# A change to a kernel

A Trainium2 kernel in raw Bass. Each change is traced through the code before it is run; then its result is given, and at the end why.

## The inputs

From the reference program:

~~~python
kernel_name = 'mk_cond_seq_d4_seqx_r4_44f69a'
~~~

The reference program's inputs, by name, type and shape:

~~~text
x: float32 [16, 256, 256]
cond_1024: float32 [16, 256]
L0_cond_wq: float32 [256, 256]
L0_cond_wk: float32 [64, 256]
L0_cond_wv: float32 [64, 256]
L0_cond_wo: float32 [256, 256]
L0_cond_w1: float32 [1024, 256]
L0_cond_b1: float32 [1024]
L0_cond_w2: float32 [256, 1024]
L0_cond_b2: float32 [256]
L0_cond_wc: float32 [1536, 256]
L0_cond_bc: float32 [1536]
L1_cond_Wqkv: float32 [256, 768]
L1_cond_Wproj: float32 [256, 256]
L1_cond_bproj: float32 [256]
L1_cond_W1: float32 [256, 1024]
L1_cond_b1: float32 [1024]
L1_cond_W2: float32 [1024, 256]
L1_cond_b2: float32 [256]
L1_cond_g1: float32 [256]
L1_cond_be1: float32 [256]
L1_cond_g2: float32 [256]
L1_cond_be2: float32 [256]
L1_cond_Wada: float32 [256, 1536]
L1_cond_bada: float32 [1536]
L2_cond_Wqkv: float32 [256, 768]
L2_cond_bqkv: float32 [768]
L2_cond_Wproj: float32 [256, 256]
L2_cond_bproj: float32 [256]
L2_cond_W1: float32 [256, 1024]
L2_cond_b1: float32 [1024]
L2_cond_W2: float32 [1024, 256]
L2_cond_b2: float32 [256]
L2_cond_Wt: float32 [256, 1536]
L2_cond_bt: float32 [1536]
L2_cond_g1: float32 [256]
L2_cond_be1: float32 [256]
L2_cond_g2: float32 [256]
L2_cond_be2: float32 [256]
L3_cond_g1: float32 [256]
L3_cond_g2: float32 [256]
L3_cond_w_qkv: float32 [256, 768]
L3_cond_b_qkv: float32 [768]
L3_cond_w_ao: float32 [256, 256]
L3_cond_b_ao: float32 [256]
L3_cond_w_fc: float32 [256, 2048]
L3_cond_b_fc: float32 [2048]
L3_cond_w_fo: float32 [1024, 256]
L3_cond_b_fo: float32 [256]
L3_cond_w_t1: float32 [256, 512]
L3_cond_b_t1: float32 [512]
L3_cond_w_t2: float32 [256, 1024]
L3_cond_b_t2: float32 [1024]
~~~

## The kernel

This version passes the check below. Parts that the changes do not touch are left out, as marked.

~~~python
import numpy as np
import concourse.bass as bass
from concourse import mybir
from contextlib import ExitStack
F32 = mybir.dt.float32
F32R = mybir.dt.float32r
BF16 = mybir.dt.bfloat16
ALU = mybir.AluOpType
ACT = mybir.ActivationFunctionType
AX = mybir.AxisListType
P = 128
NL = 4
NSEQ = 16
T = 256
D = 256
H = 16
HD = D // H
DFF = 1024
NT = T // P
KD = D // P
NJ = DFF // P
HB = H // 2
STK = 48
ROWS = 64
# ... lines 25 to 27 left out
NTILE = NL * NSEQ
SCALE = HD ** -0.5
MASKED = -1.0e30
EPS = (1e-5, 1e-5, 1e-5, float(np.finfo(np.float32).eps))
CAUSAL, ROPE = 1, 3
QKV_BIAS = (False, False, True, True)
WQ_COLS = (3 * D, 3 * D, 3 * D, 5 * D)
W1_COLS = (DFF, DFF, DFF, 2 * DFF)
V_SC1, V_SH1, V_SC2, V_SH2, V_G1, V_BE1, V_G2, V_BE2, V_BQ, V_BK, V_BV, V_BQR, V_BKR = range(0, 26, 2)
V_B1 = 26
V_T1 = 42
# ... lines 39 to 46 stand in the diff
SPLIT_AT = (12, 13)
def build(nc, a, out):
    ctx = ExitStack()
    with ctx:
        def sb(name, shape, dt=F32):
            return ctx.enter_context(nc.sbuf_tensor(name, shape, dt))
        def sem(name):
            return ctx.enter_context(nc.semaphore(name))
        X = sb("X", [P, NSEQ, NT, D])
        IDENT = sb("IDENT", [P, P])
        IDENTB = sb("IDENTB", [P, P], BF16)
        MASK = sb("MASK", [P, 2, NT, P], BF16)
        ROT = sb("ROT", [P, 2, T])
        VEC = sb("VEC", [P, NL, NVEC])
        COND = sb("COND", [P, NL, 8, NSEQ])
        HALF = sb("HALF", [P, NT])
        WQ = [[sb(f"WQ{p}{x}", [P, KD, max(WQ_COLS[p::2])], F32R) for x in "hl"] for p in range(2)]
        WO = [sb(f"WO{x}", [P, KD, D], F32R) for x in "hl"]
        XQ = sb("XQ", [P, NT, D])
        TOK = sb("TOK", [P, NT, D])
        ST1, ST2 = sb("ST1", [P, NT, 6]), sb("ST2", [P, NT, 6])
# ... lines 68 to 74 stand in the diff
        H2 = [sb(f"H2{x}", [P, KD, T], F32R) for x in "hl"]
        QHL = sb("QHL", [P, 2, KD, T], F32R)
        KHL = sb("KHL", [P, 2, KD, T], F32R)
        QS = sb("QS", [P, HB, T], F32R)
# ... lines 79 to 85 stand in the diff
        G = sb("G", [P, RING, T])
        GH = [sb(f"GH{x}", [P, RING, T], F32R) for x in "hl"]
        GA = sb("GA", [P, 2, D])
        GM = sb("GM", [P, 2, D])
        B = ctx.enter_context(nc.psum_tensor("B", [P, 8, 512], F32))
        def bank(n, parts=2):
            return B[:, n, :].rearrange("p (a b) -> p a b", a=parts)
        sp_x = [sem(f"sp_x{half}") for half in range(2)]
        sp_const, sp_cw, sp_gs = sem("sp_const"), [sem(f"sp_cw{l}") for l in range(NL)], sem("sp_gs")
        sp_raw = [sem(f"sp_raw{i}") for i in range(RAWS)]
        sp_ga, sp_gm, sp_out = (sem("sp_" + x) for x in ("ga", "gm", "out"))
        sp_stk, sp_mt = [[sem(f"sp_{x}{half}") for half in range(2)] for x in ("stk", "mt")]
        pe_h1, pe_q, pe_k, pe_v, pe_s, pe_mt, pe_st, pe_pv, pe_ot1, pe_ot2, pe_wo, pe_h2, pe_up, pe_dn = (
            sem("pe_" + x) for x in ("h1", "q", "k", "v", "s", "mt", "st", "pv", "ot1", "ot2", "wo", "h2", "up", "dn"))
        ac_h1, ac_v, ac_mt, ac_exp, ac_o, ac_ot, ac_h2, ac_g, ac_w = (
            sem("ac_" + x) for x in ("h1", "v", "mt", "exp", "o", "ot", "h2", "g", "w"))
        dv_st1, dv_mv1, dv_xn1, dv_st2, dv_mv2, dv_xn2, dv_h1, dv_h2, dv_qh, dv_q, dv_kh, dv_k = (
            sem("dv_" + x) for x in ("st1", "mv1", "xn1", "st2", "mv2", "xn2", "h1", "h2", "qh", "q", "kh", "k"))
        dv_max, dv_rz, dv_on, dv_ot, dv_wo, dv_dn, dv_gh, dv_g, dv_rot, dv_rot2 = (
            sem("dv_" + x) for x in ("max", "rz", "on", "ot", "wo", "dn", "gh", "g", "rot", "rot2"))
        po_t1, po_rs1, po_t2, po_rs2, po_h1, po_h2, po_gl, po_xb1, po_x1, po_xb2, po_x2, po_w, po_init = (
# ... lines 107 to 112 left out
        g_scr = nc.dram_tensor("gate_scratch", [NL - 1, NSEQ, 4, D], F32, kind="Internal").ap()
# ... lines 114 to 138 left out
        def load_raw(sp, ns):
            for n in ns:
                if n >= RAWS:
                    wait_low(sp, n - RAWS)
                l, what, k, c = order[n]
                src = a[f"w{what}{l}"].rearrange("(k p) n -> p k n", p=P)
                sp.dma_start(raw_view(n), src[:, k, c]).then_inc(sp_raw[n % RAWS], 16)
        def split_hi(ac, n):
            ac.wait_ge(sp_raw[n % RAWS], 16 * (n // RAWS + 1))
            nc.scalar.activation(hi_lo(n)[0], raw_view(n), ACT.Copy).then_inc(ac_w, 1)
        def split_lo(eng, tensor_tensor, s_lo, l, what):
            for n in numbers(l, what):
                eng.wait_ge(ac_w, n + 1)
                hi, lo = hi_lo(n)
                tensor_tensor(lo, raw_view(n), hi.bitcast(F32), ALU.subtract).then_inc(s_lo, 1)
        with ExitStack() as early:
            def esb(name, shape, dt=F32):
                return early.enter_context(nc.sbuf_tensor(name, shape, dt))
# ... lines 157 to 173 left out
            def _(sp):
                x_in = a["x"].rearrange("s (t p) d -> p s t d", p=P)
                sp.dma_start(CT[:], a["c_t"]).then_inc(sp_cw[0], 16)
                sp.dma_start(VEC[:], a["vec"]).then_inc(sp_cw[0], 16)
                for l in range(3):
                    sp.dma_start(CW[l][:], a[f"cw{l}"].rearrange("(k p) n -> p k n", p=P)).then_inc(sp_cw[l], 16)
                    sp.dma_start(RB[l], a["rows"][l].partition_broadcast(NSEQ)).then_inc(sp_cw[l], 16)
                    if l == 0:
                        sp.dma_start(X[:, 0:8], x_in[:, 0:8]).then_inc(sp_x[0], 16)
                sp.dma_start(CT1, a["cw_t1"].rearrange("(k p) n -> p k n", p=P)).then_inc(sp_cw[ROPE], 16)
                sp.dma_start(CT2, a["cw_t2"].rearrange("(k p) n -> p k n", p=P)).then_inc(sp_cw[ROPE], 16)
                load_raw(sp, numbers(0, "q") + numbers(0, "o"))
                sp.dma_start(IDENT[:], a["ident"]).then_inc(sp_const, 16)
                sp.dma_start(ROT[:], a["rot"]).then_inc(sp_const, 16)
                sp.dma_start(MASK[:], a["mask"]).then_inc(sp_const, 16)
                sp.dma_start(IDENTB[:], a["ident_b"]).then_inc(sp_const, 16)
                sp.wait_ge(vr, 6)
                sp.dma_start(g_scr.rearrange("l s r d -> s l r d"), GR).then_inc(sp_gs, 16)
                sp.wait_ge(pm, NL)
                sp.dma_start(X[:, 8:16], x_in[:, 8:16]).then_inc(sp_x[1], 16)
                sp.wait_ge(sp_gs, 16)
                sp.wait_ge(sp_x[0], 16)
                sp.wait_ge(sp_const, 64)
            @block.gpsimd
            def _(po):
                nc.gpsimd.memset(HALF[:], -0.5).then_inc(po_init, 1)
                nc.gpsimd.memset(QS[:].bitcast(F32), 0.0).then_inc(po_init, 1)
# ... lines 201 to 204 left out
                po.wait_ge(po_init, 4)
                nc.gpsimd.memset(V[:, :, :, HD:HD + 1], 1.0).then_inc(po_init, 1)
                po.wait_ge(po_init, 5)
            @block.scalar
            def _(ac):
                ac.wait_ge(sp_cw[0], 16 * 4)
# ... lines 211 to 213 left out
                ac.wait_ge(pt, 1)
                for k in range(KD):
                    nc.scalar.activation(SLU[:, k, :], t1tile[:, KD + k, :], ACT.Silu,
                                         bias=VEC[:, ROPE, V_T1 + KD + k:V_T1 + KD + k + 1]).then_inc(ct, 1)
# ... lines 218 to 248 left out
            def _(dv):
# ... lines 250 to 255 left out
                for l in range(NL):
                    if l == ROPE:
                        dv.wait_ge(ct, KD)
                        for k in range(KD):
                            nc.vector.scalar_tensor_tensor(Z3[:, k, :], t1tile[:, k, :], VEC[:, ROPE, V_T1 + k:V_T1 + k + 1],
                                                           SLU[:, k, :], ALU.add, ALU.mult).then_inc(vz, 1)
                    else:
# ... lines 263 to 267 left out
                        for r in range(2):
                            nc.vector.tensor_tensor(GR[:, l, 2 * r + 1, :], GR[:, l, 2 * r, :], RB[l][:, 2 * r + 1, :],
                                                    ALU.mult).then_inc(vr, 1)
# ... lines 271 to 286 left out
        class Step:
            def __init__(self, t, layer):
                fixed = isinstance(t, int)
                self.first = fixed and t == -2
                def stage(tile):
                    there = not fixed or 0 <= tile < NTILE
                    l = tile // NSEQ if fixed else layer
                    before = max(0, min(tile, NTILE)) if fixed else tile
# ... lines 295 to 316 left out
        def at_least(eng, s, value):
            if not isinstance(value, int) or value > 0:
                eng.wait_ge(s, value)
        def apart(eng):
            eng.nop(nofuse=True)
        def hidden_hi(eng, s, j):
            if s.lm == ROPE:
                eng.wait_ge(dv_gh, NJ * (s.m - NSEQ * ROPE) + j + 1)
            else:
                eng.wait_ge(ac_g, NJ * s.m + j + 1)
        def last_user(banks, h):
            return max((g for g in range(h) if banks[g] == banks[h]), default=None)
# ... lines 329 to 344 left out
        def _(pe):
# ... lines 346 to 356 left out
                n = numbers(l, what)[-1]
                pe.wait_ge(ac_w, n + 1)
                wait_low(pe, n)
            def body(s):
                def mask(transposed, n):
                    dst = B[:, n, :].rearrange("p (b c) -> p b c", b=4)[:, 0:4:3, :]
# ... lines 363 to 382 stand in the diff
                            last = nc.tensor.matmul(bank(banks[h])[:, i, :], QS[b:b + STK, p, i * P:(i + 1) * P],
                                                    KS[b:b + STK, p, :], start=(i == 0 or s.la != CAUSAL),
                                                    stop=(s.la != CAUSAL), skip_group_check=(s.la == CAUSAL))
                            if s.la != CAUSAL and i == NT - 1:
                                last.then_inc(pe_s, 1)
                    if s.la == CAUSAL:
                        for h in (2 * p, 2 * p + 1):
                            mask(0, banks[h]).then_inc(pe_s, 1)
                def up(j):
                    m, dst = s.m, bank(3 - j % 2)
                    if j == 0:
                        weights(s.lm, "1")
                        pe.wait_ge(dv_h2, m + 1)
                        pe.wait_ge(po_h2, m + 1)
# ... lines 397 to 400 left out
                    elif s.lm == ROPE:
                        pe.wait_ge(dv_g, NJ * (m - NSEQ * ROPE) + j - 1)
                    else:
                        pe.wait_ge(ac_g, NJ * m + j - 1)
# ... lines 405 to 408 left out
                def down(j, tiles=range(NT)):
# ... lines 410 to 415 left out
                    pe.wait_ge(po_gl, NJ * m + j + 1)
# ... lines 417 to 421 left out
                    if i == NT - 1:
                        last.then_inc(pe_dn, 1)
# ... lines 424 to 436 left out
                def outputs_to_features():
                    pe.wait_ge(dv_on, 2 * s.r + 2)
                    to_features(bank(6), TOK).then_inc(pe_ot2, 1)
                def output_projection():
                    weights(s.lr, "o")
                    pe.wait_ge(ac_ot, s.r + 1)
                    pe.wait_ge(dv_ot, s.r + 1)
                    for i in range(NT):
                        for k in range(KD):
                            last = product(bank(0)[:, i, :], [x[:, k, i * P:(i + 1) * P] for x in H1],
                                           [w[:, k, :] for w in WO], k == 0, k == KD - 1)
                    last.then_inc(pe_wo, 1)
                def norm_1():
                    pe.wait_ge(dv_xn1, s.q + 1)
                    at_least(pe, dv_q, s.nq)
                    at_least(pe, dv_on, 2 * s.r_done)
# ... lines 453 to 458 stand in the diff
                scored = s.a is not None
                def query(f):
                    if s.q is None:
                        return
                    if f == 0:
                        weights(s.lq, "q")
                        pe.wait_ge(dv_h1, s.q + 1)
                        pe.wait_ge(po_h1, s.q + 1)
                        if rope:
                            at_least(pe, dv_wo, s.r_done)
# ... lines 469 to 471 left out
                    if f == KD - 1:
                        last.then_inc(pe_q, 1)
                def key(f):
                    if s.q is None:
                        return
                    if f == 0:
                        if s.m is not None:
                            if s.lm == ROPE:
                                pe.wait_ge(dv_g, NJ * (s.m - NSEQ * ROPE) + NJ)
                            else:
                                pe.wait_ge(ac_g, NJ * s.m + NJ)
# ... lines 483 to 485 left out
                    if rope:
                        last = project(bank(2)[:, f, :], cols(wq, 4 * D + f * P), H1)
                    if f == KD - 1:
                        last.then_inc(pe_k, 1)
                def values(i):
                    if s.q is None:
                        return
                    if rope and i == 0:
                        pe.wait_ge(dv_k, s.q + 1)
                    for k in range(KD):
                        last = product(bank(2)[:, i, :], [x[:, k, i * P:(i + 1) * P] for x in H1],
# ... lines 497 to 519 stand in the diff
                            at_least(pe, dv_k, s.q_done)
                    for k in range(NT):
                        for half in range(2):
                            h, b = 2 * p + half, ROWS * half
                            last = nc.tensor.matmul(bank(banks[h])[:, k, :], KS[b:b + ROWS, p, k * P:(k + 1) * P],
                                                    QS[b:b + ROWS, p, :], start=(k == 0 or s.la != CAUSAL),
                                                    stop=(s.la != CAUSAL), skip_group_check=(s.la == CAUSAL))
                            if s.la != CAUSAL and k == NT - 1:
                                last.then_inc(pe_st, 1)
                    if s.la == CAUSAL:
                        for h in (2 * p, 2 * p + 1):
                            mask(1, banks[h]).then_inc(pe_st, 1)
                def outputs(g):
                    a_ = s.a
# ... lines 534 to 540 stand in the diff
                        c = slice(k * P if s.la == CAUSAL else 0, T)
                        for j in range(4):
                            h = 4 * g + j
                            last = nc.tensor.matmul(bank(6 + g // 2)[32 * j:32 * j + 32, g % 2, c],
                                                    V[:, k, h, :], PR[:, h % PRING, k, c],
                                                    start=(k == 0), stop=(k == NT - 1))
# ... lines 547 to 576 left out
                down_if(4)
                scores_if(2)
                up_if(7)
                if s.q is not None:
                    norm_1()
                scores_if(3)
# ... lines 583 to 588 stand in the diff
                scores_if(6)
                key(0)
# ... lines 591 to 601 stand in the diff
                        if p >= 3 and p % 2 == 1 and p < HP - 1:
                            outputs((p - 3) // 2)
                        if rope and p in (5, 6):
                            values(p - 5)
                    for g in (2, 3):
                        outputs(g)
# ... lines 608 to 614 left out
        def _(ac):
            def table(function):
                nc.scalar.activation(SPARE[:], HALF[:, 0:1], function).then_inc(ac_table, 1)
            def cond(s, layer, sequence, c):
                return COND[:, layer, c, seq(sequence)]
            def body(s):
# ... lines 621 to 625 left out
                for j in range(NJ) if s.m is not None else ():
                    m = s.m
                    ac.wait_ge(pe_up, NJ * m + j + 1)
# ... lines 629 to 631 left out
                    if s.lm == ROPE:
                        nc.scalar.activation(G[:, j % RING, :], bank(3 - j % 2)[:, 1, :], ACT.Silu,
                                             bias=VEC[:, ROPE, V_B1 + NJ + j:V_B1 + NJ + j + 1]).then_inc(ac_g, 1)
                    else:
                        at_least(ac, pe_dn, NJ * m + j + 1 - RING)
                        for dst in (G, GH[0]):
                            last = nc.scalar.activation(dst[:, j % RING, :], bank(3 - j % 2)[:, 0, :], ACT.Gelu,
                                                        bias=VEC[:, s.lm, V_B1 + j:V_B1 + j + 1])
                        last.then_inc(ac_g, 1)
                    if j == 3 and s.r is not None:
                        outputs_hi(s)
                    if j == NJ - 1:
                        modulate(s, s.q, s.lq, s.sq, 0)
                if s.a is None:
# ... lines 646 to 656 stand in the diff
                        src = bank(ST_BANKS[s.lq == ROPE][h])
                        if s.la == CAUSAL:
                            for k in range(NT):
                                last = nc.scalar.activation(PR[:, h % PRING, k, k * P:T], src[:, k, k * P:T], ACT.Exp,
                                                            scale=SCALE)
# ... lines 662 to 667 stand in the diff
                            modulate(s, s.r, s.lr, s.sr, 1, (h - 2 * NORM2_AT - 3) // 2)
                        if h == 12:
                            evacuate(s, 0)
                    table(ACT.Silu if s.table_m == ROPE else ACT.Gelu)
                    evacuate(s, 1)
                if s.q is not None:
                    ac.wait_ge(pe_v, s.q + 1)
                    at_least(ac, pe_pv, 4 * s.a_done)
                    nc.scalar.activation(V[:, :, :, 0:HD], B[:, 2, :].rearrange("p (i h d) -> p i h d", i=NT, h=H),
                                         ACT.Copy).then_inc(ac_v, 1)
                for n in splits:
                    split_hi(ac, n)
            def outputs_hi(s):
                ac.wait_ge(pe_ot2, s.r + 1)
# ... lines 682 to 688 left out
                last.then_inc(ac_ot, 1)
            def evacuate(s, half):
                ac.wait_ge(pe_pv, 4 * s.a + 2 * half + 2)
                at_least(ac, pe_ot1, 2 * s.r_done)
                nc.scalar.activation(OR[:, 2 * half:2 * half + 2, :], bank(6 + half), ACT.Copy).then_inc(ac_o, 1)
            def modulate(s, tile, layer, sequence, second, only=None):
# ... lines 695 to 704 left out
                ac.wait_ge(s_pe, tile + 1)
# ... lines 706 to 712 left out
        def _(dv):
            def statistics(x, st, mv, s_st, s_mv, n):
                for i in range(NT):
                    last = nc.vector.bn_stats(st[:, i, :], x[i])
                last.then_inc(s_st, 1)
                dv.wait_ge(s_st, n + 1)
                apart(dv)
                for i in range(NT):
                    last = nc.vector.bn_aggr(mv[:, i, :], st[:, i, :])
                last.then_inc(s_mv, 1)
            def normalise(dst, x, mv, rs, s_xn, rms):
                for i in range(NT):
                    if rms:
                        last = nc.vector.tensor_scalar(dst[:, i, :], x[i], rs[:, i:i + 1], None, ALU.mult)
                    else:
                        last = nc.vector.tensor_scalar(dst[:, i, :], x[i], mv[:, i, 0:1], rs[:, i:i + 1],
                                                       ALU.subtract, ALU.mult)
                last.then_inc(s_xn, 1)
            def tokens(sequence):
# ... lines 732 to 741 stand in the diff
                                                           op=ALU.max, axis=AX.X, negate=True)
                    else:
                        last = nc.vector.tensor_reduce(NEGM[:, :, c], src, op=ALU.max, axis=AX.X, negate=True)
                    last.then_inc(dv_max, 1)
                def hidden(j):
                    m = s.m
                    if s.lm == ROPE:
                        dv.wait_ge(ac_g, NJ * m + j + 1)
                        nc.vector.scalar_tensor_tensor(G[:, j % RING, :], bank(3 - j % 2)[:, 0, :],
                                                       VEC[:, ROPE, V_B1 + j:V_B1 + j + 1], G[:, j % RING, :],
                                                       ALU.add, ALU.mult).then_inc(dv_g, 1)
                        dv.wait_ge(dv_g, NJ * (m - NSEQ * ROPE) + j + 1)
                        at_least(dv, pe_dn, NJ * m + j + 1 - RING)
                        nc.vector.tensor_copy(GH[0][:, j % RING, :], G[:, j % RING, :]).then_inc(dv_gh, 1)
                def maxima(p):
                    if s.a is not None:
                        maximum(2 * p)
                        maximum(2 * p + 1)
                def split_1():
                    if s.q is None:
                        return
                    dv.wait_ge(ac_h1, s.q + 1)
                    at_least(dv, pe_v, s.nq)
# ... lines 765 to 771 stand in the diff
                        nc.vector.reciprocal(RZ[:, i, :], heads[:, :, HD]).then_inc(dv_rz, 1)
                        dv.wait_ge(dv_rz, 2 * s.r + i + 1)
                        nc.vector.tensor_tensor(TOK[:, i, :].rearrange("p (h d) -> p h d", h=H), heads[:, :, 0:HD],
                                                RZ[:, i, :].unsqueeze(2).to_broadcast([P, H, HD]),
                                                ALU.mult).then_inc(dv_on, 1)
                def outputs_lo():
                    dv.wait_ge(ac_ot, s.r + 1)
                    if QKV_BIAS[s.lr]:
# ... lines 780 to 785 left out
                    last.then_inc(dv_ot, 1)
                for j in range(NJ):
                    if s.m is not None:
                        hidden(j)
                    if s.r is not None:
                        if j == 1:
                            normalised_outputs()
                        if j == 3:
                            outputs_lo()
                        if j == 4:
                            dv.wait_ge(pe_wo, s.r + 1)
                            multiply(s, bank(0), GA, sp_ga, s.r, s.lr).then_inc(dv_wo, 1)
# ... lines 798 to 839 stand in the diff
                    split_lo(dv, nc.vector.tensor_tensor, dv_w, s.conv_12, "1")
            def multiply(s, src, rows, s_rows, n, layer):
                if layer == ROPE:
                    return nc.vector.tensor_copy(TOK[:], src)
                dv.wait_ge(s_rows, 16 * (n + 1))
                return nc.vector.tensor_tensor(TOK[:], src, rows[:, 0:1, :].to_broadcast([P, NT, D]), ALU.mult)
            def split_qk(s, s_pe, dst, nbank, nswap, vb, vbr, s_hi, s_lo, which):
                dv.wait_ge(s_pe, s.q + 1)
                for half in range(2):
                    at_least(dv, sp_stk[half], STACKED * s.nq)
                if s.lq == ROPE:
                    if s.m is not None:
                        dv.wait_ge(po_gl, NJ * s.m_done)
                    if which == 1:
                        dv.wait_ge(dv_q, s.q + 1)
                    r = s.q - NSEQ * ROPE
                    for c, nb, b in ((0, nbank, vb), (1, nswap, vbr)):
                        for f in range(KD):
                            last = nc.vector.scalar_tensor_tensor(G[:, 2 * c + f, :], bank(nb)[:, f, :],
                                                                  VEC[:, ROPE, b + f:b + f + 1], ROT[:, c, :],
                                                                  ALU.add, ALU.mult)
                    last.then_inc(dv_rot, 1)
                    dv.wait_ge(dv_rot, 2 * r + which + 1)
                    nc.vector.tensor_tensor(G[:, 0:2, :], G[:, 0:2, :], G[:, 2:4, :], ALU.add).then_inc(dv_rot2, 1)
                    dv.wait_ge(dv_rot2, 2 * r + which + 1)
                    nc.vector.tensor_copy(dst[:, 0], G[:, 0:2, :]).then_inc(s_hi, 1)
                    dv.wait_ge(s_hi, s.q + 1)
                    nc.vector.tensor_tensor(dst[:, 1], G[:, 0:2, :], dst[:, 0].bitcast(F32), ALU.subtract).then_inc(s_lo, 1)
                elif QKV_BIAS[s.lq]:
                    for f in range(KD):
                        last = nc.vector.tensor_scalar(dst[:, 0, f, :], bank(nbank)[:, f, :],
                                                       VEC[:, s.lq, vb + f:vb + f + 1], None, ALU.add)
                    last.then_inc(s_hi, 1)
                    dv.wait_ge(s_hi, s.q + 1)
                    for f in range(KD):
                        last = nc.vector.scalar_tensor_tensor(dst[:, 1, f, :], bank(nbank)[:, f, :],
                                                              VEC[:, s.lq, vb + f:vb + f + 1],
                                                              dst[:, 0, f, :].bitcast(F32), ALU.add, ALU.subtract)
                    last.then_inc(s_lo, 1)
                else:
                    nc.vector.tensor_copy(dst[:, 0], bank(nbank)).then_inc(s_hi, 1)
                    dv.wait_ge(s_hi, s.q + 1)
                    nc.vector.tensor_tensor(dst[:, 1], bank(nbank), dst[:, 0].bitcast(F32), ALU.subtract).then_inc(s_lo, 1)
# ... lines 883 to 903 stand in the diff
                return X[:, seq(sequence), :, :].rearrange("p a t d -> p (a t) d")
            def residual_1(s):
                x = x_of(s.sr)
                po.wait_ge(dv_xn1, s.r + 1)
                po.wait_ge(sp_ga, 16 * (s.r + 1))
                apart(po)
                nc.gpsimd.tensor_tensor(x, x, GA[:, 1:2, :].to_broadcast([P, NT, D]), ALU.add).then_inc(po_xb1, 1)
                po.wait_ge(po_xb1, s.r + 1)
                po.wait_ge(dv_wo, s.r + 1)
                apart(po)
                nc.gpsimd.tensor_tensor(x, x, TOK[:], ALU.add).then_inc(po_x1, 1)
            def body(s):
                for j in range(NJ):
                    if s.m is not None:
                        hidden_hi(po, s, j)
                        nc.gpsimd.tensor_tensor(GH[1][:, j % RING, :], G[:, j % RING, :], GH[0][:, j % RING, :].bitcast(F32),
                                                ALU.subtract).then_inc(po_gl, 1)
# ... lines 921 to 931 stand in the diff
                    po.wait_ge(sp_gm, 16 * (m + 1))
                    apart(po)
                    nc.gpsimd.tensor_tensor(xm, xm, GM[:, 1:2, :].to_broadcast([P, NT, D]), ALU.add).then_inc(po_xb2, 1)
                    po.wait_ge(po_xb2, m + 1)
# ... lines 936 to 943 stand in the diff
                    split_lo(po, nc.gpsimd.tensor_tensor, po_w, s.conv_12, "2")
            def low_1(s):
                if s.q is None:
                    return
                po.wait_ge(dv_h1, s.q + 1)
                nc.gpsimd.tensor_tensor(H1[1][:], HF[:], H1[0][:].bitcast(F32), ALU.subtract).then_inc(po_h1, 1)
            steps(po, body)
        @block.sync
        def _(sp):
            def hold(s, value):
                at_least(sp, s, value)
                apart(sp)
            def rows(dst, layer, sequence, half):
                if layer == ROPE:
                    return dst[:], a["rows_last"][half].partition_broadcast(P)
                src = g_scr[layer, seq(sequence), 2 * half:2 * half + 2, :].rearrange("a r d -> (a r) d")
                return dst[:], src.partition_broadcast(P)
            def store(s, tile, sequence):
                hold(po_x2, tile + 1)
                o = out[seq(sequence), :, :].rearrange("a (t p) d -> p (a t) d", p=P)
                sp.dma_start(o, X[:, seq(sequence), :, :].rearrange("p a t d -> p (a t) d")).then_inc(sp_out, 16)
            def body(s):
                if s.r is not None:
                    hold(dv_wo, s.nr)
                    hold(po_xb1, s.nr)
                    sp.dma_start(*rows(GA, s.lr, s.sr, 0)).then_inc(sp_ga, 16)
                if s.m is not None:
                    hold(dv_dn, s.nm)
                    hold(po_xb2, s.nm)
                    sp.dma_start(*rows(GM, s.lm, s.sm, 1)).then_inc(sp_gm, 16)
# ... lines 974 to 984 stand in the diff
                    hold(pe_dn, NJ * NSEQ * s.conv_12)
                load_raw(sp, loads[:RAWS])
                if s.q is not None:
                    for half in range(2):
                        hold(sp_stk[half], STACKED * s.nq)
                    for s_dv, src, dst, ranks in ((dv_q, QHL, QS, (0, 1, 0)), (dv_k, KHL, KS, (0, 0, 1))):
                        hold(s_dv, s.q + 1)
                        if s.a is not None and dst is QS:
                            hold(pe_st, H * (s.a + 1))
                        for half in range(2):
                            for r, x in enumerate(ranks):
                                row = ROWS * half + HD * r
                                sp.dma_start(dst[row:row + HD, :, :].bitcast(F32),
                                             src[:, x, half, :].bitcast(F32)).then_inc(sp_stk[half], 16)
# ... lines 999 to 1001 left out
            sp.wait_ge(sp_out, 16 * NSEQ)
def lay_out(i):
# ... lines 1004 to 1012 left out
        return np.repeat(w.T.reshape(D, 4, 1, HD), rep, axis=2).reshape(D, D)
# ... lines 1014 to 1063 left out
    row, col = np.arange(P)[:, None], np.arange(P)[None, :]
# ... lines 1065 to 1078 left out
~~~

## The check

Each version is built for the chip and then run in the instruction-level simulator with its race detector on. The run must end, and the outputs must be finite and agree with the reference within bounds. A version can fail by a data race, a semaphore race, a deadlock, NaN or inf, wrong values, a read of memory that it has not written, or a refusal by the build. The simulator fills memory that was never written with NaN and refuses most reads of bytes that still belong to an earlier tile.

## Change 1, to the kernel above

~~~diff
--- before.py
+++ after.py
@@ -39,8 +39,9 @@
 NVEC = 46
 C_S1, C_B1, C_S2, C_B2 = 0, 2, 4, 6
 HP = H // 2
-S_BANKS = ((4, 5) * 3 + (0, 6) + (4, 5) + (0, 6) + (4, 5) * 2, (4, 5) * HP)
-ST_BANKS = ((4, 5, 1, 3) * 4, (4, 5) * 3 + (1, 3) + (4, 5, 1, 3) * 2)
+HQ = H // 4
+S_BANKS = (4, 5) * HP
+ST_BANKS = ((0, 7) + (4, 5, 1, 3) * 3 + (4, 5), (4, 5) * 3 + (1, 3) + (4, 5, 1, 3) * 2)
 NORM2_AT = 4
 CHUNK = 512
 RAWS = 2
@@ -68,7 +69,7 @@
         SPARE = sb("SPARE", [P, 1])
         MV1, MV2 = sb("MV1", [P, NT, 2]), sb("MV2", [P, NT, 2])
         RS1, RS2 = sb("RS1", [P, NT]), sb("RS2", [P, NT])
-        TV = sb("TV", [P, NT])
+        TV1, TV2 = sb("TV1", [P, NT]), sb("TV2", [P, NT])
         RAW = [sb(f"RAW{i}", [P, CHUNK]) for i in range(RAWS)]
         HF = sb("HF", [P, KD, T])
         H1 = [sb(f"H1{x}", [P, KD, T], F32R) for x in "hl"]
@@ -79,7 +80,7 @@
         KS = sb("KS", [P, HB, T], F32R)
         V = sb("V", [P, NT, H, 32])
         NEGM = sb("NEGM", [P, NT, H])
-        MT = sb("MT", [H, T], F32R)
+        MT = sb("MT", [HB, 2, T], F32R)
         PR = sb("PR", [P, PRING, NT, T])
         OR = sb("OR", [P, 4, T])
         RZ = sb("RZ", [P, NT, H])
@@ -363,20 +364,13 @@
                     return nc.tensor.matmul(dst, IDENTB[:], MASK[:, transposed], start=False, stop=True,
                                             skip_group_check=True)
                 def score_pair(p):
-                    a_, banks = s.a, S_BANKS[rope]
+                    a_, banks = s.a, S_BANKS
                     if p == 0:
                         at_least(pe, ac_exp, H * s.na)
                         for half in range(2):
                             pe.wait_ge(sp_stk[half], STACKED * (a_ + 1))
-                    for h in (2 * p, 2 * p + 1):
-                        before = last_user(banks, h)
-                        if before is not None:
-                            pe.wait_ge(dv_max, H * a_ + before + 1)
-                        elif banks[h] == 0:
-                            at_least(pe, dv_wo, s.r_done)
-                        elif banks[h] == 6:
-                            at_least(pe, dv_ot, s.r_done)
-                            at_least(pe, ac_ot, s.r_done)
+                    if p > 0:
+                        pe.wait_ge(dv_max, H * a_ + 2 * p)
                     for i in range(NT):
                         for half in range(2):
                             h, b = 2 * p + half, ROWS * half
@@ -453,6 +447,8 @@
                     to_features(bank(1), XQ).then_inc(pe_h1, 1)
                 def norm_2():
                     at_least(pe, dv_q, s.q_done)
+                    if s.a is not None and not rope:
+                        pe.wait_ge(ac_exp, H * s.a + 1)
                     pe.wait_ge(dv_xn2, s.r + 1)
                     to_features(bank(0), TOK).then_inc(pe_h2, 1)
                 wq, rope = WQ[s.lq % 2], s.lq == ROPE
@@ -497,23 +493,27 @@
                                        [w[:, k, 2 * D:3 * D] for w in wq], k == 0, k == KD - 1)
                     if i == NT - 1:
                         last.then_inc(pe_v, 1)
-                def maxima_to_rows():
-                    a_ = s.a
-                    pe.wait_ge(dv_max, H * a_ + H)
-                    at_least(pe, ac_ot, s.r_done)
-                    at_least(pe, dv_ot, s.r_done)
+                def maxima_to_rows(part):
+                    pe.wait_ge(dv_max, H * s.a + HB * (part + 1))
+                    if part == 0:
+                        at_least(pe, ac_ot, s.r_done)
+                        at_least(pe, dv_ot, s.r_done)
                     for i in range(NT):
-                        last = nc.tensor.transpose(B[0:H, 6, i * P:(i + 1) * P], NEGM[:, i, :], IDENT[:])
+                        last = nc.tensor.transpose(B[0:HB, 6, part * T + i * P:part * T + (i + 1) * P],
+                                                   NEGM[:, i, HB * part:HB * part + HB], IDENT[:])
                     last.then_inc(pe_mt, 1)
                 def transposed_pair(p):
                     a_, banks = s.a, ST_BANKS[rope]
-                    if p == 0:
-                        for half in range(2):
-                            pe.wait_ge(sp_mt[half], 16 * (a_ + 1))
-                    for h in (2 * p, 2 * p + 1):
-                        before = last_user(banks, h)
-                        if before is not None:
-                            pe.wait_ge(ac_exp, H * a_ + before + 1)
+                    if p % HQ == 0:
+                        pe.wait_ge(sp_mt[p // HQ], 32 * (a_ + 1))
+                    before = last_user(banks, 2 * p + 1)
+                    if before is not None:
+                        pe.wait_ge(ac_exp, H * a_ + before + 1)
+                    for h in (2 * p, 2 * p + 1) if before is None else ():
+                        if banks[h] == 0:
+                            at_least(pe, dv_wo, s.r_done)
+                        elif banks[h] == 7:
+                            at_least(pe, dv_dn, s.m_done)
                         elif banks[h] == 1:
                             at_least(pe, dv_q, s.q_done)
                         elif banks[h] == 3:
@@ -534,7 +534,7 @@
                     pe.wait_ge(ac_exp, H * a_ + 4 * g + 4)
                     if g == 0:
                         pe.wait_ge(ac_v, a_ + 1)
-                        pe.wait_ge(ac_mt, a_ + 1)
+                        pe.wait_ge(ac_mt, 2 * (a_ + 1))
                     if g == 2:
                         at_least(pe, dv_dn, s.m_done)
                     for k in range(NT):
@@ -583,6 +583,8 @@
                 down_if(5, 6)
                 scores_if(4)
                 down_if(7)
+                if scored:
+                    maxima_to_rows(0)
                 query(0)
                 scores_if(5)
                 query(1)
@@ -591,11 +593,12 @@
                 scores_if(7)
                 key(1)
                 if s.a is not None:
-                    maxima_to_rows()
                     if not rope:
+                        transposed_pair(0)
                         values(0)
                         values(1)
-                    for p in range(HP):
+                    maxima_to_rows(1)
+                    for p in range(0 if rope else 1, HP):
                         transposed_pair(p)
                         if p == NORM2_AT and s.r is not None:
                             norm_2()
@@ -646,11 +649,13 @@
                     modulate(s, s.r, s.lr, s.sr, 1)
                 if s.a is not None:
                     a_ = s.a
-                    ac.wait_ge(pe_mt, a_ + 1)
-                    for half in range(2):
-                        at_least(ac, sp_mt[half], 16 * s.na)
-                    nc.scalar.activation(MT[:], B[0:H, 6, 0:T], ACT.Copy).then_inc(ac_mt, 1)
+                    def rows_of_maxima(part):
+                        ac.wait_ge(pe_mt, 2 * a_ + part + 1)
+                        at_least(ac, sp_mt[part], 32 * s.na)
+                        nc.scalar.activation(MT[:, part, :], B[0:HB, 6, part * T:part * T + T],
+                                             ACT.Copy).then_inc(ac_mt, 1)
                     table(ACT.Exp)
+                    rows_of_maxima(0)
                     for h in range(H):
                         ac.wait_ge(pe_st, H * a_ + h + 1)
                         at_least(ac, pe_pv, 4 * a_ + h // 4 - 1)
@@ -662,6 +667,8 @@
                         else:
                             last = nc.scalar.activation(PR[:, h % PRING, :, :], src, ACT.Exp, scale=SCALE)
                         last.then_inc(ac_exp, 1)
+                        if h == 1:
+                            rows_of_maxima(1)
                         if h in SPLIT_AT and splits:
                             split_hi(ac, splits.pop(0))
                         if h in (2 * NORM2_AT + 3, 2 * NORM2_AT + 5):
@@ -732,10 +739,10 @@
                 return [X[:, seq(sequence), i, :] for i in range(NT)]
             def body(s):
                 def maximum(h):
-                    a_, src, c = s.a, bank(S_BANKS[s.lq == ROPE][h]), HB * (h % 2) + h // 2
+                    a_, src, c = s.a, bank(S_BANKS[h]), HB * (h // HB) + HQ * (h % 2) + h // 2 % HQ
                     dv.wait_ge(pe_s, H * a_ + h + 1)
                     if h == 0:
-                        at_least(dv, pe_mt, s.na)
+                        at_least(dv, pe_mt, 2 * s.na)
                     if s.la == CAUSAL:
                         for i in range(NT):
                             last = nc.vector.tensor_reduce(NEGM[:, i, c:c + 1], src[:, i, 0:(i + 1) * P],
@@ -765,7 +772,7 @@
                     at_least(dv, pe_wo, s.r_done)
                     nc.vector.tensor_copy(H1[0][:], HF[:]).then_inc(dv_h1, 1)
                 def normalised_outputs():
-                    at_least(dv, po_x2, s.nm)
+                    at_least(dv, pe_h2, s.nr)
                     for i in range(NT):
                         dv.wait_ge(pe_ot1, 2 * s.r + i + 1)
                         heads = B[:, i, :].rearrange("p (h c) -> p h c", h=H)
@@ -798,42 +805,57 @@
                     if j >= 4:
                         maxima(j - 4)
                 split_1()
-                for p in range(4, HP):
-                    maxima(p)
+                maxima(4)
+                maxima(5)
+                if s.m is not None:
+                    dv.wait_ge(pe_dn, NJ * s.m + NJ)
+                    at_least(dv, po_x1, s.r_done)
+                    multiply(s, bank(7), GM, sp_gm, s.m, s.lm).then_inc(dv_dn, 1)
+                maxima(6)
                 def statistics_2():
                     if s.r is not None:
                         dv.wait_ge(po_x1, s.r + 1)
                         statistics(tokens(s.sr), ST2, MV2, dv_st2, dv_mv2, s.r)
-                if s.lq == ROPE:
-                    statistics_2()
-                if s.q is not None:
-                    split_qk(s, pe_q, QHL, 1, 0, V_BQ, V_BQR, dv_qh, dv_q, 0)
-                if s.lq != ROPE:
+                def statistics_1():
+                    if s.n is not None:
+                        if isinstance(s.n, int) and s.n == 4:
+                            dv.wait_ge(sp_x[1], 16)
+                        if s.ln > 0:
+                            dv.wait_ge(po_x2, s.n - (NSEQ - 1))
+                        statistics(tokens(s.sn), ST1, MV1, dv_st1, dv_mv1, s.n)
+                def normalise_2():
+                    if s.r is not None:
+                        dv.wait_ge(po_rs2, s.r + 1)
+                        at_least(dv, po_x2, s.m_done)
+                        normalise(TOK, tokens(s.sr), MV2, RS2, dv_xn2, s.lr == ROPE)
+                def split_q():
+                    if s.q is not None:
+                        split_qk(s, pe_q, QHL, 1, 0, V_BQ, V_BQR, dv_qh, dv_q, 0)
+                def split_k():
                     if s.q is not None:
                         split_qk(s, pe_k, KHL, 3, 2, V_BK, V_BKR, dv_kh, dv_k, 1)
+                if s.lq == ROPE:
+                    maxima(7)
                     statistics_2()
-                if s.r is not None:
-                    dv.wait_ge(po_rs2, s.r + 1)
-                    normalise(TOK, tokens(s.sr), MV2, RS2, dv_xn2, s.lr == ROPE)
-                if s.lq == ROPE and s.q is not None:
-                    split_qk(s, pe_k, KHL, 3, 2, V_BK, V_BKR, dv_kh, dv_k, 1)
+                    split_q()
+                    statistics_1()
+                    normalise_2()
+                    split_k()
+                else:
+                    split_q()
+                    maxima(7)
+                    split_k()
+                    statistics_2()
+                    statistics_1()
+                    normalise_2()
+                if s.n is not None:
+                    dv.wait_ge(po_rs1, s.n + 1)
+                    at_least(dv, pe_h1, s.q_done)
+                    normalise(XQ, tokens(s.sn), MV1, RS1, dv_xn1, s.ln == ROPE)
                 if s.r is not None:
                     dv.wait_ge(ac_h2, s.r + 1)
                     at_least(dv, pe_up, NJ * s.m_done)
                     nc.vector.tensor_copy(H2[0][:], HF[:]).then_inc(dv_h2, 1)
-                if s.m is not None:
-                    dv.wait_ge(pe_dn, NJ * s.m + NJ)
-                    at_least(dv, pe_h2, s.r_done)
-                    multiply(s, bank(7), GM, sp_gm, s.m, s.lm).then_inc(dv_dn, 1)
-                if s.n is not None:
-                    if isinstance(s.n, int) and s.n == 4:
-                        dv.wait_ge(sp_x[1], 16)
-                    if s.ln > 0:
-                        dv.wait_ge(po_x2, s.n - (NSEQ - 1))
-                    statistics(tokens(s.sn), ST1, MV1, dv_st1, dv_mv1, s.n)
-                    dv.wait_ge(po_rs1, s.n + 1)
-                    at_least(dv, pe_h1, s.q_done)
-                    normalise(XQ, tokens(s.sn), MV1, RS1, dv_xn1, s.ln == ROPE)
                 if s.conv_q is not None:
                     split_lo(dv, nc.vector.tensor_tensor, dv_w, s.conv_q, "q")
                 if s.conv_12 is not None:
@@ -883,21 +905,21 @@
             steps(dv, body)
         @block.gpsimd
         def _(po):
-            def rstd(mv, rs, s_mv, s_t, s_rs, n, layer):
+            def rstd(mv, rs, tv, s_mv, s_t, s_rs, n, layer):
                 po.wait_ge(s_mv, n + 1)
                 if layer == ROPE:
-                    nc.gpsimd.tensor_tensor(TV[:], mv[:, :, 0], mv[:, :, 0], ALU.mult).then_inc(s_t, 1)
+                    nc.gpsimd.tensor_tensor(tv[:], mv[:, :, 0], mv[:, :, 0], ALU.mult).then_inc(s_t, 1)
                     po.wait_ge(s_t, n + 2 * (n - NSEQ * ROPE) + 1)
-                    nc.gpsimd.tensor_tensor(TV[:], TV[:], mv[:, :, 1], ALU.add).then_inc(s_t, 1)
+                    nc.gpsimd.tensor_tensor(tv[:], tv[:], mv[:, :, 1], ALU.add).then_inc(s_t, 1)
                     po.wait_ge(s_t, n + 2 * (n - NSEQ * ROPE) + 2)
                     apart(po)
-                    nc.gpsimd.tensor_scalar(TV[:], TV[:], EPS[layer], None, ALU.add).then_inc(s_t, 1)
+                    nc.gpsimd.tensor_scalar(tv[:], tv[:], EPS[layer], None, ALU.add).then_inc(s_t, 1)
                     po.wait_ge(s_t, n + 2 * (n - NSEQ * ROPE) + 3)
                 else:
                     apart(po)
-                    nc.gpsimd.tensor_scalar(TV[:], mv[:, :, 1], EPS[layer], None, ALU.add).then_inc(s_t, 1)
+                    nc.gpsimd.tensor_scalar(tv[:], mv[:, :, 1], EPS[layer], None, ALU.add).then_inc(s_t, 1)
                     po.wait_ge(s_t, n + 1)
-                nc.gpsimd.tensor_tensor(rs[:], TV[:], HALF[:], ALU.pow).then_inc(s_rs, 1)
+                nc.gpsimd.tensor_tensor(rs[:], tv[:], HALF[:], ALU.pow).then_inc(s_rs, 1)
             def bias_rows(layer, n):
                 return not (layer == 0 and n == 0)
             def x_of(sequence):
@@ -921,11 +943,6 @@
                     if j == 5 and s.r is not None:
                         residual_1(s)
                 low_1(s)
-                if s.r is not None:
-                    rstd(MV2, RS2, dv_mv2, po_t2, po_rs2, s.r, s.lr)
-                    po.wait_ge(ac_h2, s.r + 1)
-                    po.wait_ge(dv_h2, s.r + 1)
-                    nc.gpsimd.tensor_tensor(H2[1][:], HF[:], H2[0][:].bitcast(F32), ALU.subtract).then_inc(po_h2, 1)
                 if s.m is not None:
                     m, xm = s.m, x_of(s.sm)
                     po.wait_ge(dv_xn2, m + 1)
@@ -936,8 +953,14 @@
                     po.wait_ge(dv_dn, m + 1)
                     apart(po)
                     nc.gpsimd.tensor_tensor(xm, xm, TOK[:], ALU.add).then_inc(po_x2, 1)
+                if s.r is not None:
+                    rstd(MV2, RS2, TV2, dv_mv2, po_t2, po_rs2, s.r, s.lr)
                 if s.n is not None:
-                    rstd(MV1, RS1, dv_mv1, po_t1, po_rs1, s.n, s.ln)
+                    rstd(MV1, RS1, TV1, dv_mv1, po_t1, po_rs1, s.n, s.ln)
+                if s.r is not None:
+                    po.wait_ge(ac_h2, s.r + 1)
+                    po.wait_ge(dv_h2, s.r + 1)
+                    nc.gpsimd.tensor_tensor(H2[1][:], HF[:], H2[0][:].bitcast(F32), ALU.subtract).then_inc(po_h2, 1)
                 if s.conv_o is not None:
                     split_lo(po, nc.gpsimd.tensor_tensor, po_w, s.conv_o, "o")
                 if s.conv_12 is not None:
@@ -974,11 +997,12 @@
                     if s.lm == ROPE and not (isinstance(s.m, int) and s.m == NSEQ * ROPE):
                         store(s, s.m - 1, s.sm - 1)
                 if s.a is not None:
-                    hold(ac_mt, s.a + 1)
-                    for half in range(2):
-                        row = ROWS * half + STK
-                        sp.dma_start(QS[row:row + 1, :, :].bitcast(F32),
-                                     MT[HB * half:HB * half + HB, :].bitcast(F32)).then_inc(sp_mt[half], 16)
+                    for part in range(2):
+                        hold(ac_mt, 2 * s.a + part + 1)
+                        for half in range(2):
+                            row = ROWS * half + STK
+                            sp.dma_start(QS[row:row + 1, HQ * part:HQ * part + HQ, :].bitcast(F32),
+                                         MT[HQ * half:HQ * half + HQ, part, :].bitcast(F32)).then_inc(sp_mt[part], 16)
                 loads = s.new_weights(numbers)
                 if s.conv_12:
                     hold(pe_up, NJ * NSEQ * s.conv_12)
~~~

### Trace

1. Hunks in order.
- Constants: `S_BANKS` becomes (4,5)×8; non-rope `ST_BANKS` becomes (0,7),(4,5,1,3)×3,(4,5); `HQ`=4.
- `TV` splits into `TV1`, `TV2`.
- `MT` becomes [8,2,256].
- `score_pair`: one wait, `dv_max >= 16a+2p`.
- `norm_2`: new `ac_exp` wait (bank 0).
- `maxima_to_rows(part)`: bank 6, `pe_mt` twice per tile.
- `transposed_pair`: `sp_mt[part]` at 32 per tile; first-use waits for banks 0, 7, 1, 3.
- `outputs`: `ac_mt >= 2(a+1)`.
- PE order: part 0 early, `transposed_pair(0)` before `values`, part 1 after.
- ACT: `rows_of_maxima(0)` before the loop, part 1 after h=1.
- DVE: new `NEGM` column, `pe_mt` doubled; `normalised_outputs` waits on `pe_h2`; bank-7 `multiply` moved early; statistics reordered.
- Pool: `tv` argument; `po_x2` block moved before both `rstd`.
- SP: four DMAs from `MT` into `QS` rows 48 and 112.

2. Does the index map hold? `c = 8*(h//8) + 4*(h%2) + h//2 % 4`: h=0→0, h=1→4, h=7→7, h=8→8, h=15→15. `MT[4*half+x, part]` holds head 8·part+2x+half, which is pair 4·part+x, and that is the `QS` slot the DMA writes. Part 0 needs heads 0..7, so `dv_max >= 16a+8`. The map is consistent.

3. Counts: two DMAs of 16 per part give 32 per tile on `sp_mt[part]`; `pe_mt` and `ac_mt` rise by 2 per tile, and every printed wait is doubled. `MT` overwrite waits `sp_mt[part] >= 32*s.na`. Only whole multiples of 32 are awaited, so no partial count is met.

4. Score banks: pair p reuses 4/5 after `dv_max >= 16a+2p`, which covers heads 2p−2 and 2p−1. Pair 0 keeps its `ac_exp` wait. Closed.

5. Do the SP writes to `QS` row 48 meet score reads? Scores read `QS[b:b + STK]`, rows 0..47 and 64..111, so the sets are disjoint. Part 1 writes slots 4..7 while pairs 0..3 read slots 0..3. Previous tile's transposed reads: the DMA follows `ac_mt`, `pe_mt`, `dv_max`, `pe_s` of this tile, whose pair 0 waited `ac_exp >= 16*na`. That chain covers it.

6. Bank 6 holds both parts, columns 0..255 and 256..511, partitions 0..7. The Trainium skill, "PSUM — Partial Sum Buffer", states that a TensorE write and a ScalarE read of one bank and quadrant collide even on disjoint columns. Is ACT's part-0 copy finished before part 1's transposes? Non-rope: `transposed_pair(0)` comes first and waits `sp_mt[0] >= 32(a+1)`, which follows `hold(ac_mt, 2a+1)`. That closes it.

7. The rope branch skips that call: `maxima_to_rows(1)` is issued before `transposed_pair(0)`, and its only own wait is `dv_max >= 16a+16`. Earlier printed PE waits after `maxima_to_rows(0)`: `query(0)` waits `ac_w` and `wait_low` in `weights`, for splits of an earlier step, then `dv_h1`, `po_h1`, `dv_wo`; `key(0)` waits `dv_g` or `ac_g`; `scores_if` waits `dv_max`. `dv_h1` follows `ac_h1`, raised by `modulate(..., 0)` at j=7, which precedes `rows_of_maxima(0)` in ACT order. `maxima(4..7)` wait only `pe_s`; the `multiply` waits `pe_dn`, `po_x1`, `sp_gm`. SP loads `GM` before its `ac_mt` holds. No printed wait carries `ac_mt >= 2a+1` to PE here, so ACT's read of bank 6 columns 0..255 and PE's write of columns 256..511 are unordered. The bytes differ; bank and quadrant are the same. First met when `lq` is 3 with `s.a` set, around a=47. In time, three score pairs, queries and keys separate the two, while ACT has only `table(ACT.Exp)` ahead of the copy, so overlap is unlikely but not excluded by any semaphore.

8. `NEGM` and `outputs(0)`: part 1's DVE writes to columns 8..15 are disjoint from part 0's read. `outputs(0)` writes bank 6 after `ac_mt >= 2(a+1)`. `maxima_to_rows(0)` against the previous `evacuate`: in steady state `ac_ot` of r follows it on ACT. Closed.

9. Bank 0 for head 0: `dv_wo >= r_done` covers the projection read. In the transition step nothing rope-specific uses bank 0 when non-rope. `norm_2` rewrites bank 0 after `ac_exp >= 16a+1`, head 0. Closed by that new line.

10. Bank 7 for head 1: `dv_dn >= m_done` orders it after the moved `multiply`. `outputs(2)` rewrites bank 7 after `ac_exp >= 16a+12`. Next step's `down` waits are left out.

11. `TOK` life cycle per step: `normalised_outputs` writes, PE reads, `multiply` (bank 0) writes, Pool reads (`po_x1`), bank-7 `multiply` writes after `po_x1 >= r_done`, Pool reads (`po_x2`), `normalise_2` writes after `po_x2 >= m_done`, `norm_2` reads (`pe_h2`), next `normalised_outputs` waits `pe_h2 >= nr`. `pe_h2` follows `dv_xn2`, which follows `po_x2`, so the dropped wait is implied. In a last step with m and no r, `po_x1 >= r_done` does not cover the earlier `norm_2` read, but `pe_dn` of m follows `up(m)`, which waits `dv_h2`, after `ac_h2`, after `pe_h2`. Covered.

12. Is there a cycle? PE `maxima_to_rows(0)` needs maxima(0..3), done in DVE's j loop after `scores_if(3)`. DVE maxima(5) needs `scores_if(5)`, after `query(0)`, which needs `split_1` and `low_1`; both come earlier. `multiply` needs `down(7)`, already issued. Non-rope `split_q` needs `query(1)`; `maxima(7)` needs `scores_if(7)`, which waits on maxima(6). ACT's h=1 `rows_of_maxima(1)` needs PE part 1, behind `values` only. Pair 1 (banks 4,5) follows part 1's `dv_max` wait. Rope: ACT h=0 needs pair 0, after part 1; `rows_of_maxima(1)` is then free. Pool: `po_x2` needs `dv_dn`, then `rstd` 2, `rstd` 1, matching DVE's order. `statistics_1` waits `po_x2 >= n-15`, long met. No cycle appears.

13. `TV1`/`TV2`: each is written before its read; the next use waits `s_mv`, after a `normalise` that waited `s_rs`. `MV1`, `ST1` reuse follows the earlier `normalise` through `dv_st` waits. `MT` grows by 1 KiB per partition; the total cannot be formed.

14. Weighing: counts, indices, `TOK` and banks 0 and 7 close on printed lines, and no deadlock is found. The one open place is step 7: in rope steps ACT's copy out of bank 6 and the part-1 transposes into bank 6 have no ordering wait among the printed lines, a bank conflict that the race detector can report regardless of timing. Lines 469 to 471 and 483 to 485 are left out. Forecast: a data race on bank 6 in the rope steps, with a pass as the alternative.

Verdict before the run: it fails with a data race (chance of passing: 42 in 100).

### Result

The version failed with a data race.

~~~text
PsumBankConflict: PSUM bank conflict (core 0): PE WRITE(B) and the earlier Activation READ(B) both use PSUM bank 6, partitions 0-31, and nothing orders them: the earlier instruction is Activation instruction #2410 and engine PE is only synchronized with Activation instructions through #2408.
Prior Instruction I-11273 : ACT Activation wait:S[sp_mt0]>=1504 out=[dt.float32r@MT_set:[[512, 8], [1, 256]]] in=[dt.float32@B_set+3072:[[4096, 8], [1, 256]], 0, 1, 0] func=ActivationFunctionType.Copy  update:S[ac_mt]++1
Current Instruction I-5964 :  PE Matmult wait:S[dv_max]>=768 out=[dt.float32@B_set+3328:[[4096, 8], [1, 128]]] in=[dt.float32@IDENT_set:[[128, 128], [1, 128]], dt.float32@NEGM_set+8:[[32, 128], [1, 8]]] start_tensor_calc=True stop_tensor_calc=True is_transpose=True tile_size=(128, 32) tile_position=(0, 0) 
~~~

## Trying a fix

Step 7: `sp_mt0>=1504` is 32·47, ACT's part-0 copy for a=47; `dv_max>=768` is 16·48, PE's part-1 transpose at 3328 = 6·512+256. PE reaches #2408, not #2410. `maxima_to_rows(1)` needs `ac_mt >= 2a+1`; waiting inside covers both branches.

~~~diff
--- before.py
+++ after.py
@@ -496,4 +496,6 @@
                 def maxima_to_rows(part):
                     pe.wait_ge(dv_max, H * s.a + HB * (part + 1))
+                    if part == 1:
+                        pe.wait_ge(ac_mt, 2 * s.a + 1)
                     if part == 0:
                         at_least(pe, ac_ot, s.r_done)
~~~

The part-0 copy raises `ac_mt` to 2a+1 when it completes, so PE's second write of bank 6 follows it. No cycle arises: that copy needs only part 0's transposes, earlier ACT work and the previous tile's `sp_mt[0]`. No count or allocation changes. The remaining risk is a later fault in the rope steps that this stop hid, in the reordered `TOK` or bank 7 uses; a pass is more likely. Chance of passing: 77 in 100.

The patched version passed the check.

The run confirms that the wait on `ac_mt` removes the reported conflict and that the forecast's feared hidden fault did not appear in the check; the patched version was not run on a chip. The patch cures the fault. In the non-rope branch the order already held through `sp_mt[0]`, so the wait adds none there. In rope steps it gives up only the forbidden overlap on bank 6; the change stays whole.

## Why change 1 failed

The Trainium skill, "PSUM — Partial Sum Buffer", gives the rule: two engines that access one bank and quadrant at the same time collide even on disjoint columns. The earlier kernel had one transpose group per tile, and `outputs(0)`, its next PE write to that bank, waited on `ac_mt`.

On a chip, an overlap would raise `PSUM_COLLISION` and could give the copy wrong maxima; whether the two overlap in time is not run.

The trace in hindsight. Step 7 decided it, and step 6 supplied the rule.

Step 12's "behind `values` only" leaves out part 1's own wait, `dv_max >= 16a+16`, which needs DVE's `maxima(7)`; no cycle follows.

Step 13 names the wrong wait for `ST1`: `bn_stats` rewrites it before the `dv_st1` wait of the same call. The order comes from `po_rs1`, which DVE waited on before the earlier `normalise` and which follows `dv_mv1`.

The message settles step 14's doubt: the left-out lines in `query` and `key` do not order the pair. Step 8's claim about the previous `evacuate` and step 10's `down` waits rested on left-out lines, so step 14's "close on printed lines" is too strong for bank 7; the patched version keeps those places and passes the check.

To carry over. When column halves of one PSUM bank are written by TensorE and read by ScalarE or VectorE in the same quadrant, check in every branch of the issue order that the write of one half and the read of the other cannot overlap: one of them must wait, directly or through a chain, on the other's completion. A chain that runs through a call under `if not rope:` does not exist in the other branch.
